# Hand-synchronised five-engine kernel for a gated, degree-normalised adjacency product and a three-layer graph network, with the next batch's matrix build interleaved into the last layer

A Trainium2 kernel in raw Bass, reviewed for correctness before it was run.

## The reference

~~~python
import numpy as np
import jax
import jax.numpy as jnp
def _softmax(x, axis=-1):
    return jax.nn.softmax(x, axis=axis)
def _gelu(x):
    return jax.nn.gelu(x, approximate=True)
def _silu(x):
    return jax.nn.silu(x)
def _sigmoid(x):
    return jax.nn.sigmoid(x)
def _layernorm(x, axis=-1, eps=1e-05):
    m = jnp.mean(x, axis=axis, keepdims=True)
    v = jnp.var(x, axis=axis, keepdims=True)
    return (x - m) / jnp.sqrt(v + eps)
def _scatter_add(tgt, idx, src, axis=0):
    return tgt.at[idx].add(src)
def _segment_sum(src, seg, n):
    return jax.ops.segment_sum(src, seg, n)
kernel_name = 'mk_adj_preln_d2_adj_r2_67130c'
def setup_inputs(seed: int=0):
    np.random.seed(seed)
    _w = jnp.asarray
    def _rec_inputs():
        import jax
        import jax.numpy as jnp
        _gk = jax.random.key(seed)
        x = -0.000929 + 1 * jax.random.normal(jax.random.fold_in(_gk, 1), (8, 2048, 64), jnp.float32)
        _a = jax.random.bernoulli(jax.random.fold_in(_gk, 2), 0.00195312, (8, 2048, 2048))
        _a = jnp.logical_or(_a, jnp.swapaxes(_a, -1, -2))
        _a = jnp.logical_or(_a, jnp.eye(2048, dtype=bool))
        _af = _a.astype(jnp.float32)
        _af = _af * jax.random.uniform(jax.random.fold_in(_gk, 3), (8, 2048, 2048), jnp.float32, 0.05, 1)
        adj = _af
        return (x, adj)
    x, adj = _rec_inputs()
    def _L0_gnn_setup():
        import jax, jax.numpy as jnp
        import numpy as np
        B, N, C, R = (4, 2048, 64, 16)
        EPS = 1e-12
        key = jax.random.key(seed)
        k_x, k_w, k_u = jax.random.split(key, 3)
        x = jax.random.normal(k_x, (B, N, C), dtype=jnp.float32)
        W = jax.random.uniform(k_w, (B, N, N), dtype=jnp.float32)
        U = 0.01 * jax.random.normal(k_u, (N, R), dtype=jnp.float32)
        w_scale = jnp.asarray(1.0, dtype=jnp.float32)
        return {'x': x, 'W': W, 'U': U, 'w_scale': w_scale}
    _L0_gnn_all = _L0_gnn_setup()
    _L0_gnn_in = {k: v for k, v in _L0_gnn_all.items() if k in ('U', 'w_scale')}
    del _L0_gnn_all
    def _L1_gnn_setup():
        import jax, jax.numpy as jnp
        import numpy as np
        B, N, D, L = (128, 325, 64, 3)
        EPS = 1e-05
        key = jax.random.key(seed)
        k = jax.random.split(key, 6)
        X = jax.random.normal(k[0], (B, N, D), dtype=jnp.float32)
        adj = jax.random.uniform(k[1], (B, N, N), dtype=jnp.float32)
        limit = float(np.sqrt(6.0 / (D + D)))
        W = jax.random.uniform(k[2], (L, D, D), minval=-limit, maxval=limit, dtype=jnp.float32)
        b = jnp.zeros((L, D), dtype=jnp.float32)
        gamma = jnp.ones((L, D), dtype=jnp.float32)
        beta = jnp.zeros((L, D), dtype=jnp.float32)
        return {'X': X, 'adj': adj, 'W': W, 'b': b, 'gamma': gamma, 'beta': beta}
    _L1_gnn_all = _L1_gnn_setup()
    _L1_gnn_in = {k: v for k, v in _L1_gnn_all.items() if k in ('W', 'b', 'gamma', 'beta')}
    del _L1_gnn_all
    return {'x': x, 'adj': adj, 'L0_gnn_U': _L0_gnn_in['U'], 'L0_gnn_w_scale': _L0_gnn_in['w_scale'], 'L1_gnn_W': _L1_gnn_in['W'], 'L1_gnn_b': _L1_gnn_in['b'], 'L1_gnn_gamma': _L1_gnn_in['gamma'], 'L1_gnn_beta': _L1_gnn_in['beta']}
def reference(x, adj, L0_gnn_U, L0_gnn_w_scale, L1_gnn_W, L1_gnn_b, L1_gnn_gamma, L1_gnn_beta):
    import jax
    import jax.numpy as jnp
    def _L0_gnn_ref(x, W, U, w_scale):
        import jax, jax.numpy as jnp
        import numpy as np
        B, N, C, R = (4, 2048, 64, 16)
        EPS = 1e-12
        Ws = 0.5 * (W + jnp.swapaxes(W, -1, -2))
        A = jax.nn.sigmoid(U @ U.T)
        K = Ws * A[None, :, :]
        deg = jnp.maximum(K.sum(axis=-1), EPS)
        d = jax.lax.rsqrt(deg)
        K = K * d[:, :, None] * d[:, None, :]
        return w_scale * jnp.einsum('bnm,bmc->bnc', K, x)
    def _L1_gnn_ref(X, adj, W, b, gamma, beta):
        import jax, jax.numpy as jnp
        import numpy as np
        B, N, D, L = (128, 325, 64, 3)
        EPS = 1e-05
        h = X
        for l in range(L):
            hw = jnp.einsum('bnd,de->bne', h, W[l])
            agg = jnp.einsum('bji,bjd->bid', adj, hw) + b[l]
            y = agg + h
            mu = jnp.mean(y, axis=-1, keepdims=True)
            var = jnp.mean(jnp.square(y - mu), axis=-1, keepdims=True)
            yn = (y - mu) * jax.lax.rsqrt(var + EPS) * gamma[l] + beta[l]
            h = jax.nn.relu(yn)
        return h
    h = jnp.maximum(_layernorm(x, axis=-1), 0.0)
    x = x + _L0_gnn_ref(h, adj, L0_gnn_U, L0_gnn_w_scale)
    h = jnp.maximum(_layernorm(x, axis=-1), 0.0)
    x = x + _L1_gnn_ref(h, adj, L1_gnn_W, L1_gnn_b, L1_gnn_gamma, L1_gnn_beta)
    return x
_drawn_inputs = setup_inputs
def setup_inputs(seed=0):
    import zlib
    import numpy as np
    out = dict(_drawn_inputs(seed))
    spreads = {'L1_gnn_b': (0.0, 0.1), 'L1_gnn_gamma': (1.0, 0.2), 'L1_gnn_beta': (0.0, 0.1)}
    factors = {'L0_gnn_U': 64.0}
    for name, (base, spread) in spreads.items():
        noise = np.random.default_rng([zlib.crc32(name.encode()), seed]).standard_normal(out[name].shape)
        drawn = base * np.exp(spread * noise) if base else spread * noise
        out[name] = jnp.asarray(drawn.astype(out[name].dtype))
    for name, factor in factors.items():
        out[name] = (out[name] * factor).astype(out[name].dtype)
    return out
~~~

## The kernel

A first version; none has passed the check yet.

The kernel keeps one batch's whole adjacency in SBUF and builds only the lower triangle of the symmetrised, sigmoid-gated matrix. It recovers the upper triangle with PE transposes while the degree-scaled product runs. The three layers reuse the resident adjacency, and each layer weight is applied after aggregation by the matmul that also turns the result back to row layout. During a batch's last layer the strips are released and reloaded and the next batch's triangle is built, so that the tensor engine stays busy. Every engine runs its own loop over batches, and counting semaphores order the engines.

~~~python
import concourse.bass as bass
from concourse import mybir
from contextlib import ExitStack
def adjacency_mixer_kernel(nc, x, adj, U, w_scale, W, bias, gamma, beta, out):
    fp32 = mybir.dt.float32
    bf16 = mybir.dt.bfloat16
    ALU = mybir.AluOpType
    ACT = mybir.ActivationFunctionType
    AX = mybir.AxisListType
    B, N, C = x.shape
    R = U.shape[1]
    L = W.shape[0]
    P = 128
    T = N // P
    CH = 512
    NC = N // CH
    TC = CH // P
    HT = T // 2
    HC = HT * C
    DEG_EPS = 1e-12
    LN_EPS = 1e-5
    BUILD = [(j, c) for j in range(T) for c in range(j // TC + 1)]
    NB = len(BUILD)
    NORMS = 4 + 2 * L
    OUTS = 2 + 2 * L
    def build_cols(j, c):
        return min((c + 1) * TC, j + 1) * P - c * CH
    def strip(j):
        return j * (j + 1) // 2 * P
    def flipped(i, c):
        return list(range(max(TC * c, i + 1), TC * (c + 1)))
    PIECES = []
    for half in range(2):
        for i in range(T):
            for c in range(half * NC // 2, (half + 1) * NC // 2):
                if TC * c <= i:
                    PIECES.append((half, i, c, False))
                if flipped(i, c):
                    PIECES.append((half, i, c, True))
    FLIPS = [(i, c) for _, i, c, turned in PIECES if turned]
    NF = len(FLIPS)
    RING = 4
    SLOTS = 2
    ctx = ExitStack()
    with ctx:
        def sb(name, shape, dt=fp32):
            return ctx.enter_context(nc.sbuf_tensor(name, shape, dt))
        def sem(name):
            return ctx.enter_context(nc.semaphore(name))
        Wt = sb("adjacency", [P, T, N])
        Kt = sb("k_lower", [P, strip(T)])
        ul = sb("u_left", [P, N], bf16)
        ur = sb("u_right", [P, N], bf16)
        xr = sb("x_residual", [P, T * C])
        hA = sb("h_a", [P, T * C])
        hB = sb("h_b", [P, T * C])
        G = sb("product_out", [P, CH])
        ident = sb("ident", [P, P])
        wl = sb("weights", [P, L, C])
        bs = sb("bias_rows", [P, L, C])
        gs = sb("gamma_rows", [P, L, C])
        be = sb("beta_rows", [P, L, C])
        ws = sb("w_scale_col", [P, 1])
        ones = sb("ones", [P, 32])
        expo = sb("minus_half", [P, T])
        rows = sb("row_sums", [P, T, NC])
        deg = sb("degree", [P, T])
        dis = sb("degree_rsqrt", [P, T])
        dout = sb("degree_out", [P, T])
        rd = sb("norm_times_degree", [P, T])
        mean = sb("mean", [P, HT])
        var = sb("variance", [P, 2, HT])
        rstd = sb("rstd", [P, 2, HT])
        KIND = 8
        cat = [Kt[:, m * T * P:(m + 1) * T * P].rearrange("p (t k) -> p t k", t=T) for m in range(2)]
        u_in = hA[:, 0:T * R].rearrange("p (t r) -> p t r", t=T)
        u_rest = [hA[:, (1 + m) * T * R:(2 + m) * T * R].rearrange("p (t r) -> p t r", t=T) for m in range(2)]
        u_part = [hB[:, m * T * R // 2:(m + 1) * T * R // 2].bitcast(bf16).rearrange("p (t r) -> p t r", t=T)
                  for m in range(3)]
        h1 = Kt[:, 0:T * C]
        turned_sb = hA[:, :].rearrange("p (s n) -> p s n", s=SLOTS)
        acc = ctx.enter_context(nc.psum_tensor("acc", [P, 2, CH], fp32))
        ring = ctx.enter_context(nc.psum_tensor("ring", [P, RING, CH], fp32))
        col = ctx.enter_context(nc.psum_tensor("column_sums", [P, CH], fp32))
        yps = ctx.enter_context(nc.psum_tensor("y_psum", [P, CH], fp32))
        w_in = [sem(f"strip_in_{j}") for j in range(T)]
        const_in = sem("const_in")
        x_in = sem("x_in")
        out_stored = sem("out_stored")
        ident_made = sem("ident_made")
        ones_made = sem("ones_made")
        u_split = sem("u_split")
        u_turned = sem("u_turned")
        u_ready = sem("u_ready")
        gate_in = sem("gate_in")
        gated = sem("gated")
        turned_in = sem("turned_in")
        summed = sem("summed")
        k_made = sem("k_made")
        cols_summed = sem("cols_summed")
        cols_out = sem("cols_out")
        cols_turned = sem("cols_turned")
        deg_made = sem("deg_made")
        dis_made = sem("dis_made")
        dh_made = sem("dh_made")
        flip_in = sem("flip_in")
        flip_out = sem("flip_out")
        flip_used = sem("flip_used")
        acc_done = sem("acc_done")
        g_out = sem("g_out")
        y_done = sem("y_done")
        centred = sem("centred")
        squared = sem("squared")
        var_made = sem("var_made")
        rstd_made = sem("rstd_made")
        h_made = sem("h_made")
        strip_free = sem("strip_free")
        result = sem("result")
        step = sem("vector_step")
        def half(ap, p):
            return ap[:, p * HC:(p + 1) * HC]
        def tiles(ap):
            return ap.rearrange("p (t c) -> p t c", c=C)
        def over_c(ap):
            return ap.unsqueeze(2).broadcast_to([P, HT, C])
        def over_t(ap):
            return ap.unsqueeze(1).broadcast_to([P, HT, C])
        reads = [h1, hA[:, :], hB[:, :]]
        writes = [hA[:, :], hB[:, :], hA[:, :]]
        block = ctx.enter_context(nc.Block())
        @block.sync
        def _(sp):
            def load_x(b):
                sp.dma_start(tiles(xr[:, :]), x[b].rearrange("(t p) c -> p t c", p=P)).then_inc(x_in, 16)
            def load_strip(b, j):
                sp.dma_start(Wt[:, j, :], adj[b, j * P:(j + 1) * P, :]).then_inc(w_in[j], 16)
            sp.dma_start(u_in, U.rearrange("(t p) r -> p t r", p=P)).then_inc(const_in, 16)
            load_strip(0, 0)
            for q in range(2):
                sp.dma_start(wl[q * C:(q + 1) * C, :, :], W.rearrange("l d e -> d l e")).then_inc(const_in, 16)
            for rows_sb, src in ((bs, bias), (gs, gamma), (be, beta)):
                sp.dma_start(rows_sb[:, :, :], src.partition_broadcast(P)).then_inc(const_in, 16)
            sp.dma_start(ws[:, :], w_scale.partition_broadcast(P)).then_inc(const_in, 16)
            load_x(0)
            for j in range(1, T):
                load_strip(0, j)
            def store(b):
                sp.wait_ge(result, 2 * b + 2)
                sp.dma_start(out[b].rearrange("(t p) c -> p t c", p=P), tiles(hA[:, :])).then_inc(out_stored, 16)
            with sp.Fori(0, B - 1) as b:
                for j in range(T):
                    if j < T - 1:
                        sp.wait_ge(strip_free, (T - 1) * b + j + 1)
                    else:
                        sp.wait_ge(acc_done, OUTS * (b + 1))
                    load_strip(b + 1, j)
                store(b)
                load_x(b + 1)
            store(B - 1)
            sp.wait_ge(out_stored, 16 * B)
        @block.tensor
        def _(pe):
            def product(bank, h, j, c):
                o = C * (c % 2)
                return nc.tensor.matmul(acc[o:o + C, bank, :], h[:, j * C:(j + 1) * C],
                                        Wt[:, j, c * CH:(c + 1) * CH], start=(j == 0), stop=(j == T - 1))
            def layer_step(b, l, j, halves=(0, 1)):
                for p in halves:
                    if j == 0:
                        pe.wait_ge(g_out, OUTS * b + 2 * l + p + 1)
                    if j % HT == 0:
                        pe.wait_ge(h_made, OUTS * b + 2 * l + j // HT + 1)
                    for c in (2 * p, 2 * p + 1):
                        m = product(p, reads[l], j, c)
                    if j == T - 1:
                        m.then_inc(acc_done, 1)
                return m
            def leave(b, n):
                pe.wait_ge(g_out, OUTS * b + n + 1)
                pe.wait_ge(var_made, NORMS * b + n + 2)
                if n == 0:
                    pe.wait_ge(deg_made, b + 1)
                for k in range(HT):
                    o = C * (k // TC)
                    rhs = ident[o:o + C, o:o + C] if n < 2 else wl[o:o + C, (n - 2) // 2, :]
                    m = nc.tensor.matmul(yps[:, k * C:(k + 1) * C],
                                         G[o:o + C, (k % TC) * P:(k % TC + 1) * P], rhs, start=True, stop=True)
                m.then_inc(y_done, 1)
            def build_unit(b, u):
                j, c = BUILD[u]
                n = build_cols(j, c)
                if not isinstance(b, int) or NB * b + u >= 2:
                    pe.wait_ge(k_made, NB * b + u - 1)
                if u == 0:
                    pe.wait_ge(flip_out, NF * b) if not isinstance(b, int) else None
                nc.tensor.matmul(ring[:, u % 2, 0:n], ul[:, j * P:(j + 1) * P], ur[:, c * CH:c * CH + n],
                                 start=True, stop=True).then_inc(gate_in, 1)
                if c == 0:
                    pe.wait_ge(w_in[j], 16 * (b + 1))
                if not isinstance(b, int) or NB * b + u >= 2:
                    pe.wait_ge(summed, NB * b + u - 1)
                for k in range(n // P):
                    m = nc.tensor.transpose(ring[:, 2 + u % 2, k * P:(k + 1) * P],
                                            Wt[:, c * TC + k, j * P:(j + 1) * P], ident[:, :])
                m.then_inc(turned_in, 1)
            def column_sums(b, u):
                j, c = BUILD[u]
                n = min(build_cols(j, c), (j - c * TC) * P)
                if n == 0:
                    return
                pe.wait_ge(k_made, NB * b + u + 1)
                m = nc.tensor.matmul(col[32 * c:32 * c + 32, 0:n], ones[:, :],
                                     Kt[:, strip(j) + c * CH:strip(j) + c * CH + n],
                                     start=(j == c * TC + 1), stop=(j == T - 1), skip_group_check=True)
                if u == NB - 1:
                    m.then_inc(cols_summed, 1)
            def build_tail(b):
                column_sums(b, NB - 2)
                column_sums(b, NB - 1)
                pe.wait_ge(cols_out, 2 * b + 2)
                pe.wait_ge(var_made, NORMS * b + 2)
                for t in range(T - 1):
                    c, k = t // TC, t % TC
                    m = nc.tensor.matmul(yps[:, t:t + 1], G[32 * c:32 * c + 1, k * P:(k + 1) * P],
                                         ones[32 * c:32 * c + 1, 0:1], start=True, stop=True)
                m.then_inc(cols_turned, 1)
            def flip(b, v):
                i, c = FLIPS[v]
                if v == 0:
                    pe.wait_ge(k_made, NB * (b + 1))
                if v >= RING:
                    pe.wait_ge(flip_out, NF * b + v - RING + 1)
                for k, j in enumerate(flipped(i, c)):
                    m = nc.tensor.transpose(ring[:, v % RING, k * P:(k + 1) * P],
                                            Kt[:, strip(j) + i * P:strip(j) + (i + 1) * P], ident[:, :])
                m.then_inc(flip_in, 1)
            def k_product(b):
                for v in range(RING - 1):
                    flip(b, v)
                pe.wait_ge(dh_made, b + 1)
                v = 0
                first = set()
                for n, (p, i, c, turned) in enumerate(PIECES):
                    o = C * (c % 2)
                    if turned:
                        if v + RING - 1 < NF:
                            flip(b, v + RING - 1)
                        pe.wait_ge(flip_out, NF * b + v + 1)
                        lo = flipped(i, c)[0] * P - c * CH
                        rhs, a, e = turned_sb[:, v % SLOTS, 0:CH - lo], lo, CH
                        v += 1
                    else:
                        a, e = 0, min(CH, (i + 1) * P - c * CH)
                        rhs = Kt[:, strip(i) + c * CH:strip(i) + c * CH + e]
                    m = nc.tensor.matmul(acc[o:o + C, p, a:e], hB[:, i * C:(i + 1) * C], rhs,
                                         start=(c not in first), stop=(i == T - 1), skip_group_check=True)
                    first.add(c)
                    if turned:
                        m.then_inc(flip_used, 1)
                    elif n + 1 == len(PIECES) or PIECES[n + 1][0] != p:
                        m.then_inc(acc_done, 1)
                    if (p, i, c) == (1, 1, NC - 1) and turned:
                        leave(b, 0)
            def full_layer(b, l):
                for j in range(T):
                    layer_step(b, l, j, (0,))
                    if j == 2:
                        leave(b, 2 * l + 1)
                for j in range(T):
                    layer_step(b, l, j, (1,))
                    if j == 2:
                        leave(b, 2 * l + 2)
            def last_layer_step(b, j):
                if j == 2:
                    for i in range(3):
                        layer_step(b, L - 1, i, (0,))
                    leave(b, 2 * L - 1)
                    for i in range(3):
                        layer_step(b, L - 1, i, (1,)).then_inc(strip_free, 1)
                elif j == T - 1:
                    layer_step(b, L - 1, j)
                elif j > 2:
                    layer_step(b, L - 1, j).then_inc(strip_free, 1)
            def window(b):
                at = 0
                u = 0
                for s in range(T):
                    lead = min(T, 4 + 3 * s // 2)
                    while at < lead:
                        last_layer_step(b, at)
                        at += 1
                    while u < NB and BUILD[u][0] == s:
                        build_unit(b + 1, u)
                        if u >= 2:
                            column_sums(b + 1, u - 2)
                        u += 1
                    if s == 9:
                        leave(b, 2 * L)
                    if s == 11:
                        leave(b, 2 * L + 1)
                build_tail(b + 1)
            pe.wait_ge(ident_made, 2)
            for m in range(2):
                pe.wait_ge(u_split, m + 1)
                for q in range(NC):
                    if m == 1:
                        pe.wait_ge(u_ready, q + 1)
                    for k in range(TC):
                        t = nc.tensor.transpose(ring[:, q, k * P:(k + 1) * P], cat[m][:, q * TC + k, :], ident[:, :])
                    t.then_inc(u_turned, 1)
            pe.wait_ge(u_ready, 2 * NC)
            pe.wait_ge(ones_made, 1)
            for u in range(NB):
                build_unit(0, u)
                if u >= 2:
                    column_sums(0, u - 2)
            build_tail(0)
            with pe.Fori(0, B - 1) as b:
                k_product(b)
                for l in range(L - 1):
                    full_layer(b, l)
                window(b)
            k_product(B - 1)
            for l in range(L - 1):
                full_layer(B - 1, l)
            for j in range(T):
                last_layer_step(B - 1, j)
            leave(B - 1, 2 * L)
            leave(B - 1, 2 * L + 1)
        @block.scalar
        def _(act):
            def gate(b, u):
                j, c = BUILD[u]
                n = build_cols(j, c)
                act.wait_ge(gate_in, NB * b + u + 1)
                nc.scalar.activation(ring[:, u % 2, 0:n], ring[:, u % 2, 0:n], ACT.Sigmoid).then_inc(gated, 1)
            def square(b, n, src):
                act.wait_ge(centred, NORMS * b + n + 1)
                nc.scalar.activation(yps[:, :], src, ACT.Square).then_inc(squared, 1)
            def product_out(b, n):
                act.wait_ge(acc_done, OUTS * b + n + 1)
                if n == 0:
                    act.wait_ge(cols_turned, b + 1)
                else:
                    act.wait_ge(y_done, OUTS * b + n)
                nc.scalar.activation(G[:, :], acc[:, n % 2, :], ACT.Copy).then_inc(g_out, 1)
            def cols_to_sbuf(b):
                act.wait_ge(cols_summed, b + 1)
                if not isinstance(b, int):
                    act.wait_ge(y_done, OUTS * b)
                nc.scalar.activation(G[0:96, :], col[0:96, :], ACT.Copy).then_inc(cols_out, 1)
                nc.scalar.activation(G[96:128, 0:CH - P], col[96:128, 0:CH - P], ACT.Copy).then_inc(cols_out, 1)
            def flip_to_sbuf(b, v):
                n = len(flipped(*FLIPS[v])) * P
                act.wait_ge(flip_in, NF * b + v + 1)
                if v == 0 and not isinstance(b, int):
                    act.wait_ge(out_stored, 16 * b)
                if v == 0 and isinstance(b, int) and b > 0:
                    act.wait_ge(out_stored, 16 * b)
                if v >= SLOTS:
                    act.wait_ge(flip_used, NF * b + v - SLOTS + 1)
                nc.scalar.activation(turned_sb[:, v % SLOTS, 0:n], ring[:, v % RING, 0:n], ACT.Copy).then_inc(flip_out, 1)
            half_flips = sum(1 for p, _, _, turned in PIECES if turned and p == 0)
            def k_and_layers(b):
                for v in range(NF):
                    if v == half_flips + 2:
                        product_out(b, 0)
                        square(b, 2, half(h1, 0))
                    flip_to_sbuf(b, v)
                product_out(b, 1)
                square(b, 3, half(h1, 1))
                for l in range(L - 1):
                    for p in range(2):
                        product_out(b, 2 + 2 * l + p)
                        square(b, 4 + 2 * l + p, half(writes[l], p))
            def last_out(b, p):
                product_out(b, 2 * L + p)
                square(b, 2 + 2 * L + p, half(writes[L - 1], p))
            for u in range(NB):
                gate(0, u)
                if u in (4, 6):
                    square(0, (u - 4) // 2, half(hB, (u - 4) // 2))
            cols_to_sbuf(0)
            with act.Fori(0, B - 1) as b:
                k_and_layers(b)
                for u in range(NB):
                    gate(b + 1, u)
                    if BUILD[u] == (9, 1):
                        product_out(b, 2 * L)
                    if BUILD[u] == (10, 1):
                        square(b, 2 + 2 * L, half(writes[L - 1], 0))
                    if BUILD[u] == (11, 1):
                        product_out(b, 2 * L + 1)
                    if BUILD[u] == (12, 1):
                        square(b, 3 + 2 * L, half(writes[L - 1], 1))
                for p in range(2):
                    square(b + 1, p, half(hB, p))
                cols_to_sbuf(b + 1)
            k_and_layers(B - 1)
            last_out(B - 1, 0)
            last_out(B - 1, 1)
        @block.gpsimd
        def _(pool):
            pool.memset(ident[:, :], 0.0).then_inc(ident_made, 1)
            pool.wait_ge(ident_made, 1)
            pool.affine_select(out=ident[:, :], in_=ident[:, :], compare_op=ALU.not_equal, fill=1.0,
                               base=0, pattern=[[-1, P]], channel_multiplier=1).then_inc(ident_made, 1)
            pool.wait_ge(ones_made, 1)
            def root(b, n):
                pool.wait_ge(var_made, NORMS * b + n + 1)
                nc.gpsimd.tensor_tensor(rstd[:, n % 2, :], var[:, n % 2, :], expo[:, 0:HT], ALU.pow).then_inc(rstd_made, 1)
            def degree_root(b):
                pool.wait_ge(deg_made, b + 1)
                nc.gpsimd.tensor_tensor(dis[:, :], deg[:, :], expo[:, :], ALU.pow).then_inc(dis_made, 1)
            with pool.Fori(0, B) as b:
                root(b, 0)
                root(b, 1)
                degree_root(b)
                for n in range(2, NORMS):
                    root(b, n)
        STEPS_BATCH = 3 * NORMS + 4 + 2 * 2 + 2 * L * 5
        @block.vector
        def _(dve):
            steps = [0]
            def link(b, instruction):
                steps[0] += 1
                instruction.then_inc(step, 1)
                dve.wait_ge(step, steps[0] + (0 if isinstance(b, int) else STEPS_BATCH * b))
            def add_transposed(b, u):
                j, c = BUILD[u]
                n = build_cols(j, c)
                at = strip(j) + c * CH
                dve.wait_ge(w_in[j], 16 * (b + 1))
                dve.wait_ge(turned_in, NB * b + u + 1)
                nc.vector.tensor_tensor(Kt[:, at:at + n], Wt[:, j, c * CH:c * CH + n], ring[:, 2 + u % 2, 0:n],
                                        ALU.add).then_inc(summed, 1)
            def times_gate(b, u):
                j, c = BUILD[u]
                n = build_cols(j, c)
                at = strip(j) + c * CH
                dve.wait_ge(summed, NB * b + u + 1)
                dve.wait_ge(gated, NB * b + u + 1)
                nc.vector.scalar_tensor_tensor(out=Kt[:, at:at + n], in0=Kt[:, at:at + n], scalar=1.0,
                                               in1=ring[:, u % 2, 0:n], op0=ALU.mult, op1=ALU.mult,
                                               accum_out=rows[:, j, c:c + 1]).then_inc(k_made, 1)
            def centre(b, n, src, dst):
                link(b, nc.vector.tensor_reduce(mean[:, :], tiles(src), AX.X, ALU.add))
                link(b, nc.vector.tensor_scalar(mean[:, :], mean[:, :], 1.0 / C, None, ALU.mult))
                nc.vector.tensor_tensor(tiles(dst), tiles(src), over_c(mean[:, :]), ALU.subtract).then_inc(centred, 1)
            def variance(b, n):
                dve.wait_ge(squared, NORMS * b + n + 1)
                link(b, nc.vector.tensor_reduce(var[:, n % 2, :], tiles(yps[:, :]), AX.X, ALU.add))
                nc.vector.tensor_scalar(var[:, n % 2, :], var[:, n % 2, :], 1.0 / C, LN_EPS, ALU.mult, ALU.add)\
                  .then_inc(var_made, 1)
            def first_norm(b, p):
                dve.wait_ge(x_in, 16 * (b + 1))
                if p == 0 and not isinstance(b, int):
                    dve.wait_ge(acc_done, OUTS * b)
                centre(b, p, half(xr, p), half(hB, p))
            def degrees(b):
                link(b, nc.vector.tensor_reduce(deg[:, :], rows[:, :, :], AX.X, ALU.add))
                dve.wait_ge(cols_turned, b + 1)
                link(b, nc.vector.tensor_tensor(deg[:, 0:T - 1], deg[:, 0:T - 1], yps[:, 0:T - 1], ALU.add))
                nc.vector.tensor_scalar(deg[:, :], deg[:, :], 0.5, DEG_EPS, ALU.mult, ALU.max).then_inc(deg_made, 1)
                dve.wait_ge(dis_made, b + 1)
                dve.wait_ge(rstd_made, NORMS * b + 2)
                link(b, nc.vector.tensor_tensor(rd[:, :], dis[:, :], rstd[:, :, :].rearrange("p a t -> p (a t)"), ALU.mult))
                link(b, nc.vector.tensor_scalar(dout[:, :], dis[:, :], ws[:, 0:1], 0.5, ALU.mult, ALU.mult))
                nc.vector.scalar_tensor_tensor(out=tiles(hB[:, :]), in0=tiles(hB[:, :]), scalar=0.0,
                                               in1=rd[:, :].unsqueeze(2).broadcast_to([P, T, C]),
                                               op0=ALU.max, op1=ALU.mult).then_inc(dh_made, 1)
            def first_residual(b, p):
                dve.wait_ge(y_done, OUTS * b + p + 1)
                ys, xs, hs = tiles(yps[:, :]), half(xr, p), half(h1, p)
                link(b, nc.vector.tensor_tensor(ys, ys, over_c(dout[:, p * HT:(p + 1) * HT]), ALU.mult))
                link(b, nc.vector.tensor_tensor(xs, yps[:, :], xs, ALU.add))
                centre(b, 2 + p, xs, hs)
            def first_relu(b, p):
                hs = half(h1, p)
                dve.wait_ge(rstd_made, NORMS * b + 3 + p)
                nc.vector.scalar_tensor_tensor(out=tiles(hs), in0=tiles(hs), scalar=0.0,
                                               in1=over_c(rstd[:, p, :]), op0=ALU.max, op1=ALU.mult).then_inc(h_made, 1)
            def layer_residual(b, l, p):
                src, dst = half(reads[l], p), half(writes[l], p)
                dve.wait_ge(y_done, OUTS * b + 3 + 2 * l + p)
                link(b, nc.vector.tensor_tensor(dst, yps[:, :], src, ALU.add))
                link(b, nc.vector.tensor_tensor(tiles(dst), tiles(dst), over_t(bs[:, l, :]), ALU.add))
                centre(b, 4 + 2 * l + p, dst, dst)
            def layer_relu(b, l, p):
                dst = half(writes[l], p)
                dve.wait_ge(rstd_made, NORMS * b + 5 + 2 * l + p)
                link(b, nc.vector.tensor_tensor(tiles(dst), tiles(dst), over_c(rstd[:, p, :]), ALU.mult))
                link(b, nc.vector.tensor_tensor(tiles(dst), tiles(dst), over_t(gs[:, l, :]), ALU.mult))
                link(b, nc.vector.tensor_tensor(tiles(dst), tiles(dst), over_t(be[:, l, :]), ALU.add))
                if l < L - 1:
                    nc.vector.tensor_scalar(dst, dst, 0.0, None, ALU.max).then_inc(h_made, 1)
                else:
                    nc.vector.scalar_tensor_tensor(out=dst, in0=dst, scalar=0.0, in1=half(xr, p),
                                                   op0=ALU.max, op1=ALU.add).then_inc(result, 1)
            def norms_to_layers(b):
                for p in range(2):
                    first_residual(b, p)
                    variance(b, 2 + p)
                    first_relu(b, p)
                for l in range(L - 1):
                    for p in range(2):
                        layer_residual(b, l, p)
                        variance(b, 4 + 2 * l + p)
                        layer_relu(b, l, p)
            dve.wait_ge(const_in, 16)
            parts_l = (0, 0, 1, 1, 0, 2, 1, 2)
            parts_r = (0, 1, 0, 1, 2, 0, 2, 1)
            nc.vector.memset(expo[:, :], -0.5)
            nc.vector.memset(rows[:, :, :], 0.0)
            nc.vector.memset(ones[:, :], 1.0).then_inc(ones_made, 1)
            rest = u_in
            for m in range(3):
                link(0, nc.vector.tensor_copy(u_part[m], rest))
                if m < 2:
                    link(0, nc.vector.tensor_tensor(u_rest[m], rest, u_part[m], ALU.subtract))
                    rest = u_rest[m]
            for side, parts in enumerate((parts_l, parts_r)):
                for q, m in enumerate(parts):
                    i = nc.vector.tensor_copy(cat[side][:, :, q * R:(q + 1) * R], u_part[m])
                i.then_inc(u_split, 1)
            for side, dst in enumerate((ul, ur)):
                for q in range(NC):
                    dve.wait_ge(u_turned, side * NC + q + 1)
                    nc.vector.tensor_copy(dst[:, q * CH:(q + 1) * CH], ring[:, q, :]).then_inc(u_ready, 1)
            dve.wait_ge(const_in, 16 * 7)
            for u in range(NB + 1):
                if u < NB:
                    add_transposed(0, u)
                if u >= 1:
                    times_gate(0, u - 1)
                if u in (3, 5):
                    first_norm(0, (u - 3) // 2)
                if u in (6, 8):
                    variance(0, (u - 6) // 2)
            degrees(0)
            before = steps[0]
            with dve.Fori(0, B - 1) as b:
                norms_to_layers(b)
                for u in range(NB + 1):
                    if u < NB:
                        add_transposed(b + 1, u)
                    if u >= 1:
                        times_gate(b + 1, u - 1)
                    at = BUILD[u] if u < NB else None
                    if at == (10, 0):
                        layer_residual(b, L - 1, 0)
                    if at == (10, 2):
                        variance(b, 2 + 2 * L)
                    if at == (11, 1):
                        layer_relu(b, L - 1, 0)
                    if at == (12, 0):
                        layer_residual(b, L - 1, 1)
                    if at == (12, 2):
                        variance(b, 3 + 2 * L)
                    if at == (13, 0):
                        layer_relu(b, L - 1, 1)
                for p in range(2):
                    first_norm(b + 1, p)
                    variance(b + 1, p)
                degrees(b + 1)
                assert steps[0] - before == STEPS_BATCH, (steps[0] - before)
            steps[0] = before + STEPS_BATCH * (B - 1)
            norms_to_layers(B - 1)
            for p in range(2):
                layer_residual(B - 1, L - 1, p)
                variance(B - 1, 2 + 2 * L + p)
                layer_relu(B - 1, L - 1, p)
_INS = ["x", "adj", "L0_gnn_U", "L0_gnn_w_scale", "L1_gnn_W", "L1_gnn_b", "L1_gnn_gamma", "L1_gnn_beta"]
def kernel(**inputs):
    import numpy as _np
    import concourse.bacc as _bacc
    from concourse import mybir as _mybir
    from concourse.bass_utils import run_bass_kernel_spmd as _run
    nc = _bacc.Bacc("TRN2", target_bir_lowering=False, num_devices=1, dynamic_dma_scratch_size=1024)
    arrays, args = {}, []
    for name in _INS:
        a = _np.ascontiguousarray(inputs[name])
        if a.ndim == 0:
            a = a.reshape(1)
        arrays[f"in_{name}_dram"] = a
        args.append(nc.dram_tensor(f"in_{name}_dram", a.shape, _mybir.dt.from_np(a.dtype), kind="ExternalInput").ap())
    shape = inputs["x"].shape
    args.append(nc.dram_tensor("out_dram", shape, _mybir.dt.float32, kind="ExternalOutput").ap())
    adjacency_mixer_kernel(nc, *args)
    r = _run(nc, [arrays], core_ids=[0])
    return r.results[0]["out_dram"]
~~~

## The check

The check is the build for the chip, then a run in the instruction-level simulator with its race detector on. The run must end, and the outputs must be finite and agree with the reference within bounds. The ways it can end:

A. it passes
B. a data race: two accesses to the same memory (SBUF, PSUM or DRAM) that nothing orders, a PSUM bank conflict among them
C. a semaphore race: a wait that different increments can meet, or an increment or clear that is not ordered with a wait and can change what the wait sees
D. deadlock or hang: instructions wait on each other for ever, whether the build finds the cycle, the simulator stops, or the run times out
E. NaN or inf turns up in an output or on the way
F. wrong values: finite, but they differ from the reference by more than the check allows
G. a read of memory that was never written or still holds another tile's data, or an access out of bounds
H. the build refuses the kernel: no space, an operand or instruction that the hardware rules do not allow, or a check of the builder such as low-precision accumulation
I. the chip stops the program with an error

## The review, before the run

**Space and shapes.** SBUF comes to about 227.7 KB per partition: `Wt` 131072, `Kt` 69632, and about 27 KB for the rest. That fits 224 KiB less the 1024-byte DMA scratch. PSUM is 2+4+1+1 = 8 banks. `NB` is 40 and `NF` is 36. The triangle indexing, `flipped`, the three-part bf16 split of U and the order (adjᵀh)W all agree with the reference.

**Accumulation bits.** In `column_sums` and `k_product` the first matmul of each chunk clears the bank for its own quadrants. Later, wider writes overwrite where the bit is clear. Safe.

**Ring banks.** The PE waits `k_made >= NB*b+u-1` and `summed >= NB*b+u-1`, which is exactly unit u-2. Flips wait for all of `k_made`, and the next build waits for all of `flip_out`. Safe.

**`yps`, prologue.** This bank deserves the least trust. It is the scratch for ACT's squares, and DVE's `variance` reads it.
- DVE runs `first_norm` at u = 3 and 5, and `variance` at u = 6 and 8.
- ACT runs `square(0, 0)` after gate 4 and `square(0, 1)` after gate 6.
- `square(0, 1)` waits only for `centred >= 2`, which DVE raises at u = 5. `variance(0, 0)` reads `yps` later, at u = 6.
- Gate 6 needs `gate_in >= 7`. The PE raises that after `k_made >= 5`, which DVE also reaches at u = 5.
- No wait on ACT covers the read at u = 6. ACT's write of all of `yps` and DVE's `tensor_reduce` of it are therefore unordered.
- The likely timing is bad too. DVE must first get `turned_in >= 7`, which the PE raises after `gate_in` 7, so half 1's squares can land before half 0's are summed.
- Both engines are also on one PSUM bank. The Trainium skill's PSUM page treats such an overlap as a collision.

In the steady loop `first_norm` and `variance` alternate, so `centred` for half 1 follows the read of half 0. Only the prologue separates them this way.

**`rows`, prologue.** `times_gate(0, 39)` writes `rows[:, 15, 3]` through `accum_out`. `degrees(0)` then starts with `tensor_reduce(deg, rows)` and no wait between them. The skill's VectorE page says the drain does not make a same-engine read-after-write safe. In later batches the links in `first_norm` cover this.

**`const_in`.** DVE waits for 16 while six more DMAs that increment the same semaphore may be in flight. The skill's DMA page warns that such a partial count can mix transfers. If the detector does not accept one queue's order, this wait is reported before anything else.

**Counts over trips.** `g_out`, `y_done` and `acc_done` rise 8 per batch and `var_made` rises 10. These match. Two counts do not:
- `link(b + 1, ...)` waits for `steps[0] + STEPS_BATCH * (b + 1)`, but at that point in trip b the count is only `steps[0] + STEPS_BATCH * b`. DVE would wait for 68 steps that it has yet to issue, at the first `first_norm(b + 1, 0)`.
- `h_made` rises 6 per batch: two from `first_relu` and four from `layer_relu`. `layer_step` waits for `OUTS * b + ...`, which is 8 per batch. Batch 1 would need 9 and have 7.

Either one hangs the run, but only at the end of trip 0 or later. The `yps` conflict comes at build unit 6, before the batch loop starts.

**Other orderings.** `G` is handed over by `y_done`, `cols_turned` and `g_out`. `hA` is protected by `out_stored`. `cat` inside `Kt` is released by `u_turned`. All safe. No other read of unwritten memory was found, and the numerics look fine.

The run should be stopped by the unordered `yps` access first, with the hangs behind it.

Chances: A 0.01, B 0.58, C 0.15, D 0.18, E 0.01, F 0.01, G 0.01, H 0.04, I 0.01

Forecast: B

## The result

The version failed with a semaphore race.

~~~text
SemaphoreRace: DVE (I-3074) waits for semaphore $116 const_in >= 16, which can be met by SP (I-52) (incremented it to 16) and also by SP (I-58) (incremented it to 96): on hardware the wait may pass after either.
~~~

## The repair

A later version passed the same check. Against the failing version:

~~~diff
--- before.py
+++ after.py
@@ -56,7 +56,7 @@
         hB = sb("h_b", [P, T * C])
         G = sb("product_out", [P, CH])
         ident = sb("ident", [P, P])
-        wl = sb("weights", [P, L, C])
+        wl = sb("weights_twice", [P, L, 2 * C])
         bs = sb("bias_rows", [P, L, C])
         gs = sb("gamma_rows", [P, L, C])
         be = sb("beta_rows", [P, L, C])
@@ -84,9 +84,11 @@
         col = ctx.enter_context(nc.psum_tensor("column_sums", [P, CH], fp32))
         yps = ctx.enter_context(nc.psum_tensor("y_psum", [P, CH], fp32))
         w_in = [sem(f"strip_in_{j}") for j in range(T)]
+        u_loaded = sem("u_loaded")
         const_in = sem("const_in")
         x_in = sem("x_in")
         out_stored = sem("out_stored")
+        wl_zeroed = sem("wl_zeroed")
         ident_made = sem("ident_made")
         ones_made = sem("ones_made")
         u_split = sem("u_split")
@@ -134,10 +136,11 @@
                 sp.dma_start(tiles(xr[:, :]), x[b].rearrange("(t p) c -> p t c", p=P)).then_inc(x_in, 16)
             def load_strip(b, j):
                 sp.dma_start(Wt[:, j, :], adj[b, j * P:(j + 1) * P, :]).then_inc(w_in[j], 16)
-            sp.dma_start(u_in, U.rearrange("(t p) r -> p t r", p=P)).then_inc(const_in, 16)
+            sp.dma_start(u_in, U.rearrange("(t p) r -> p t r", p=P)).then_inc(u_loaded, 16)
             load_strip(0, 0)
             for q in range(2):
-                sp.dma_start(wl[q * C:(q + 1) * C, :, :], W.rearrange("l d e -> d l e")).then_inc(const_in, 16)
+                sp.wait_ge(wl_zeroed, 1)
+                sp.dma_start(wl[q * C:(q + 1) * C, :, q * C:(q + 1) * C], W.rearrange("l d e -> d l e")).then_inc(const_in, 16)
             for rows_sb, src in ((bs, bias), (gs, gamma), (be, beta)):
                 sp.dma_start(rows_sb[:, :, :], src.partition_broadcast(P)).then_inc(const_in, 16)
             sp.dma_start(ws[:, :], w_scale.partition_broadcast(P)).then_inc(const_in, 16)
@@ -169,7 +172,7 @@
                     if j == 0:
                         pe.wait_ge(g_out, OUTS * b + 2 * l + p + 1)
                     if j % HT == 0:
-                        pe.wait_ge(h_made, OUTS * b + 2 * l + j // HT + 1)
+                        pe.wait_ge(h_made, 2 * L * b + 2 * l + j // HT + 1)
                     for c in (2 * p, 2 * p + 1):
                         m = product(p, reads[l], j, c)
                     if j == T - 1:
@@ -180,11 +183,10 @@
                 pe.wait_ge(var_made, NORMS * b + n + 2)
                 if n == 0:
                     pe.wait_ge(deg_made, b + 1)
-                for k in range(HT):
-                    o = C * (k // TC)
-                    rhs = ident[o:o + C, o:o + C] if n < 2 else wl[o:o + C, (n - 2) // 2, :]
-                    m = nc.tensor.matmul(yps[:, k * C:(k + 1) * C],
-                                         G[o:o + C, (k % TC) * P:(k % TC + 1) * P], rhs, start=True, stop=True)
+                rhs = ident[:, :] if n < 2 else wl[:, (n - 2) // 2, :]
+                by_chunk = yps[:, :].rearrange("p (a k c) -> p a k c", a=2, c=C)
+                for k in range(TC):
+                    m = nc.tensor.matmul(by_chunk[:, :, k, :], G[:, k * P:(k + 1) * P], rhs, start=True, stop=True)
                 m.then_inc(y_done, 1)
             def build_unit(b, u):
                 j, c = BUILD[u]
@@ -219,10 +221,11 @@
                 column_sums(b, NB - 1)
                 pe.wait_ge(cols_out, 2 * b + 2)
                 pe.wait_ge(var_made, NORMS * b + 2)
-                for t in range(T - 1):
-                    c, k = t // TC, t % TC
-                    m = nc.tensor.matmul(yps[:, t:t + 1], G[32 * c:32 * c + 1, k * P:(k + 1) * P],
-                                         ones[32 * c:32 * c + 1, 0:1], start=True, stop=True)
+                by_chunk = yps[:, 0:T].rearrange("p (c k) -> p c k", k=TC)
+                for k in range(TC):
+                    n = NC if k < TC - 1 else NC - 1
+                    m = nc.tensor.matmul(by_chunk[:, 0:n, k], G[0:32 * n, k * P:(k + 1) * P],
+                                         ident[0:32 * n, 0:32 * (n - 1) + 1:32], start=True, stop=True)
                 m.then_inc(cols_turned, 1)
             def flip(b, v):
                 i, c = FLIPS[v]
@@ -336,6 +339,8 @@
                 nc.scalar.activation(ring[:, u % 2, 0:n], ring[:, u % 2, 0:n], ACT.Sigmoid).then_inc(gated, 1)
             def square(b, n, src):
                 act.wait_ge(centred, NORMS * b + n + 1)
+                if n or not isinstance(b, int):
+                    act.wait_ge(var_made, NORMS * b + n)
                 nc.scalar.activation(yps[:, :], src, ACT.Square).then_inc(squared, 1)
             def product_out(b, n):
                 act.wait_ge(acc_done, OUTS * b + n + 1)
@@ -365,6 +370,7 @@
                 for v in range(NF):
                     if v == half_flips + 2:
                         product_out(b, 0)
+                    if v == half_flips + 8:
                         square(b, 2, half(h1, 0))
                     flip_to_sbuf(b, v)
                 product_out(b, 1)
@@ -401,6 +407,7 @@
             last_out(B - 1, 1)
         @block.gpsimd
         def _(pool):
+            pool.memset(wl[:, :, :], 0.0).then_inc(wl_zeroed, 1)
             pool.memset(ident[:, :], 0.0).then_inc(ident_made, 1)
             pool.wait_ge(ident_made, 1)
             pool.affine_select(out=ident[:, :], in_=ident[:, :], compare_op=ALU.not_equal, fill=1.0,
@@ -422,10 +429,11 @@
         @block.vector
         def _(dve):
             steps = [0]
-            def link(b, instruction):
+            steps_before = [0]
+            def link(instruction):
                 steps[0] += 1
                 instruction.then_inc(step, 1)
-                dve.wait_ge(step, steps[0] + (0 if isinstance(b, int) else STEPS_BATCH * b))
+                dve.wait_ge(step, steps[0] + steps_before[0])
             def add_transposed(b, u):
                 j, c = BUILD[u]
                 n = build_cols(j, c)
@@ -444,12 +452,12 @@
                                                in1=ring[:, u % 2, 0:n], op0=ALU.mult, op1=ALU.mult,
                                                accum_out=rows[:, j, c:c + 1]).then_inc(k_made, 1)
             def centre(b, n, src, dst):
-                link(b, nc.vector.tensor_reduce(mean[:, :], tiles(src), AX.X, ALU.add))
-                link(b, nc.vector.tensor_scalar(mean[:, :], mean[:, :], 1.0 / C, None, ALU.mult))
+                link(nc.vector.tensor_reduce(mean[:, :], tiles(src), AX.X, ALU.add))
+                link(nc.vector.tensor_scalar(mean[:, :], mean[:, :], 1.0 / C, None, ALU.mult))
                 nc.vector.tensor_tensor(tiles(dst), tiles(src), over_c(mean[:, :]), ALU.subtract).then_inc(centred, 1)
             def variance(b, n):
                 dve.wait_ge(squared, NORMS * b + n + 1)
-                link(b, nc.vector.tensor_reduce(var[:, n % 2, :], tiles(yps[:, :]), AX.X, ALU.add))
+                link(nc.vector.tensor_reduce(var[:, n % 2, :], tiles(yps[:, :]), AX.X, ALU.add))
                 nc.vector.tensor_scalar(var[:, n % 2, :], var[:, n % 2, :], 1.0 / C, LN_EPS, ALU.mult, ALU.add)\
                   .then_inc(var_made, 1)
             def first_norm(b, p):
@@ -458,22 +466,23 @@
                     dve.wait_ge(acc_done, OUTS * b)
                 centre(b, p, half(xr, p), half(hB, p))
             def degrees(b):
-                link(b, nc.vector.tensor_reduce(deg[:, :], rows[:, :, :], AX.X, ALU.add))
+                dve.wait_ge(k_made, NB * (b + 1))
+                link(nc.vector.tensor_reduce(deg[:, :], rows[:, :, :], AX.X, ALU.add))
                 dve.wait_ge(cols_turned, b + 1)
-                link(b, nc.vector.tensor_tensor(deg[:, 0:T - 1], deg[:, 0:T - 1], yps[:, 0:T - 1], ALU.add))
+                link(nc.vector.tensor_tensor(deg[:, 0:T - 1], deg[:, 0:T - 1], yps[:, 0:T - 1], ALU.add))
                 nc.vector.tensor_scalar(deg[:, :], deg[:, :], 0.5, DEG_EPS, ALU.mult, ALU.max).then_inc(deg_made, 1)
                 dve.wait_ge(dis_made, b + 1)
                 dve.wait_ge(rstd_made, NORMS * b + 2)
-                link(b, nc.vector.tensor_tensor(rd[:, :], dis[:, :], rstd[:, :, :].rearrange("p a t -> p (a t)"), ALU.mult))
-                link(b, nc.vector.tensor_scalar(dout[:, :], dis[:, :], ws[:, 0:1], 0.5, ALU.mult, ALU.mult))
+                link(nc.vector.tensor_tensor(rd[:, :], dis[:, :], rstd[:, :, :].rearrange("p a t -> p (a t)"), ALU.mult))
+                link(nc.vector.tensor_scalar(dout[:, :], dis[:, :], ws[:, 0:1], 0.5, ALU.mult, ALU.mult))
                 nc.vector.scalar_tensor_tensor(out=tiles(hB[:, :]), in0=tiles(hB[:, :]), scalar=0.0,
                                                in1=rd[:, :].unsqueeze(2).broadcast_to([P, T, C]),
                                                op0=ALU.max, op1=ALU.mult).then_inc(dh_made, 1)
             def first_residual(b, p):
                 dve.wait_ge(y_done, OUTS * b + p + 1)
                 ys, xs, hs = tiles(yps[:, :]), half(xr, p), half(h1, p)
-                link(b, nc.vector.tensor_tensor(ys, ys, over_c(dout[:, p * HT:(p + 1) * HT]), ALU.mult))
-                link(b, nc.vector.tensor_tensor(xs, yps[:, :], xs, ALU.add))
+                link(nc.vector.tensor_tensor(ys, ys, over_c(dout[:, p * HT:(p + 1) * HT]), ALU.mult))
+                link(nc.vector.tensor_tensor(xs, yps[:, :], xs, ALU.add))
                 centre(b, 2 + p, xs, hs)
             def first_relu(b, p):
                 hs = half(h1, p)
@@ -483,15 +492,15 @@
             def layer_residual(b, l, p):
                 src, dst = half(reads[l], p), half(writes[l], p)
                 dve.wait_ge(y_done, OUTS * b + 3 + 2 * l + p)
-                link(b, nc.vector.tensor_tensor(dst, yps[:, :], src, ALU.add))
-                link(b, nc.vector.tensor_tensor(tiles(dst), tiles(dst), over_t(bs[:, l, :]), ALU.add))
+                link(nc.vector.tensor_tensor(dst, yps[:, :], src, ALU.add))
+                link(nc.vector.tensor_tensor(tiles(dst), tiles(dst), over_t(bs[:, l, :]), ALU.add))
                 centre(b, 4 + 2 * l + p, dst, dst)
             def layer_relu(b, l, p):
                 dst = half(writes[l], p)
                 dve.wait_ge(rstd_made, NORMS * b + 5 + 2 * l + p)
-                link(b, nc.vector.tensor_tensor(tiles(dst), tiles(dst), over_c(rstd[:, p, :]), ALU.mult))
-                link(b, nc.vector.tensor_tensor(tiles(dst), tiles(dst), over_t(gs[:, l, :]), ALU.mult))
-                link(b, nc.vector.tensor_tensor(tiles(dst), tiles(dst), over_t(be[:, l, :]), ALU.add))
+                link(nc.vector.tensor_tensor(tiles(dst), tiles(dst), over_c(rstd[:, p, :]), ALU.mult))
+                link(nc.vector.tensor_tensor(tiles(dst), tiles(dst), over_t(gs[:, l, :]), ALU.mult))
+                link(nc.vector.tensor_tensor(tiles(dst), tiles(dst), over_t(be[:, l, :]), ALU.add))
                 if l < L - 1:
                     nc.vector.tensor_scalar(dst, dst, 0.0, None, ALU.max).then_inc(h_made, 1)
                 else:
@@ -507,7 +516,7 @@
                         layer_residual(b, l, p)
                         variance(b, 4 + 2 * l + p)
                         layer_relu(b, l, p)
-            dve.wait_ge(const_in, 16)
+            dve.wait_ge(u_loaded, 16)
             parts_l = (0, 0, 1, 1, 0, 2, 1, 2)
             parts_r = (0, 1, 0, 1, 2, 0, 2, 1)
             nc.vector.memset(expo[:, :], -0.5)
@@ -515,9 +524,9 @@
             nc.vector.memset(ones[:, :], 1.0).then_inc(ones_made, 1)
             rest = u_in
             for m in range(3):
-                link(0, nc.vector.tensor_copy(u_part[m], rest))
+                link(nc.vector.tensor_copy(u_part[m], rest))
                 if m < 2:
-                    link(0, nc.vector.tensor_tensor(u_rest[m], rest, u_part[m], ALU.subtract))
+                    link(nc.vector.tensor_tensor(u_rest[m], rest, u_part[m], ALU.subtract))
                     rest = u_rest[m]
             for side, parts in enumerate((parts_l, parts_r)):
                 for q, m in enumerate(parts):
@@ -527,7 +536,7 @@
                 for q in range(NC):
                     dve.wait_ge(u_turned, side * NC + q + 1)
                     nc.vector.tensor_copy(dst[:, q * CH:(q + 1) * CH], ring[:, q, :]).then_inc(u_ready, 1)
-            dve.wait_ge(const_in, 16 * 7)
+            dve.wait_ge(const_in, 16 * 6)
             for u in range(NB + 1):
                 if u < NB:
                     add_transposed(0, u)
@@ -540,6 +549,7 @@
             degrees(0)
             before = steps[0]
             with dve.Fori(0, B - 1) as b:
+                steps_before[0] = STEPS_BATCH * b
                 norms_to_layers(b)
                 for u in range(NB + 1):
                     if u < NB:
@@ -564,7 +574,7 @@
                     variance(b + 1, p)
                 degrees(b + 1)
                 assert steps[0] - before == STEPS_BATCH, (steps[0] - before)
-            steps[0] = before + STEPS_BATCH * (B - 1)
+            steps_before[0] = STEPS_BATCH * (B - 2)
             norms_to_layers(B - 1)
             for p in range(2):
                 layer_residual(B - 1, L - 1, p)
@@ -576,7 +586,7 @@
     import concourse.bacc as _bacc
     from concourse import mybir as _mybir
     from concourse.bass_utils import run_bass_kernel_spmd as _run
-    nc = _bacc.Bacc("TRN2", target_bir_lowering=False, num_devices=1, dynamic_dma_scratch_size=1024)
+    nc = _bacc.Bacc("TRN2", target_bir_lowering=False, num_devices=1, dynamic_dma_scratch_size=512)
     arrays, args = {}, []
     for name in _INS:
         a = _np.ascontiguousarray(inputs[name])
~~~

## Which parts matter

Each of these was run through the same check:

- only the part of the repair at lines 59 to 140 (from `wl = sb("weights", [P, L, C])`) of the failing version: was refused by the build ("AssertionError: ran out of SBUF while allocating tensor degree_out (dt.float32[128, 16]); need 64B, have 0B (base=229344, top=229344) /   line 592, in kernel: adjacency_mixer_kernel(nc, *args) /   line 69, in adjacency_mixer_kernel: dout = sb("degree_out", [P, T])")
- only the part of the repair at lines 172 to 339 (from `pe.wait_ge(h_made, OUTS * b + 2 * l + j // HT + 1)`) of the failing version: was refused by the build ("AssertionError: matmul output free dimension mismatch: expected 64 (rhs free dimension), but got 128 /   line 161, in adjacency_mixer_kernel: @block.tensor /   line 321, in _: full_layer(b, l)")
- the repair without its part at lines 172 to 339 (from `pe.wait_ge(h_made, OUTS * b + 2 * l + j // HT + 1)`) of the failing version: was refused by the build ("AssertionError: matmul output free dimension mismatch: expected 128 (rhs free dimension), but got 64 /   line 164, in adjacency_mixer_kernel: @block.tensor /   line 324, in _: full_layer(b, l)")
- the repair without its part at lines 530 to 579 (from `dve.wait_ge(const_in, 16 * 7)`) of the failing version: was refused by the build ("AssertionError: ran out of SBUF while allocating tensor degree_out (dt.float32[128, 16]); need 64B, have 0B (base=229344, top=229344) /   line 598, in kernel: adjacency_mixer_kernel(nc, *args) /   line 69, in adjacency_mixer_kernel: dout = sb("degree_out", [P, T])")

## Why

**The fault.** Seven SP transfers increment `const_in` by 16 each: U, the two halves of `wl`, `bs`, `gs`, `be` and `ws`. SP issues them with no wait between them, so all seven can be in flight together and the total is 112. DVE's program begins with `dve.wait_ge(const_in, 16)`, which is meant to say that `u_in` has landed.

The semaphore counts arrivals and does not say whose they are. The value 16 is one seventh of the total, so it identifies U only if U's sixteen increments come before all the others. No line makes that so.

**How the message arises.** In code order U takes the count to 16, the `wl` halves to 32 and 48, `bs` to 64, `gs` to 80 and `be` to 96. That fits I-52 being the U load and I-58 the `be` load, with `load_strip(0, 0)` taking I-53. These identities are counted from the code; the message does not name the transfers. It reports two different increments that can satisfy one wait. Why it picks the one to 96 out of the later ones is not shown.

The other wait on this semaphore, `dve.wait_ge(const_in, 16 * 7)`, asks for the full total. It can be met only when all seven transfers are done, and the message does not concern it.

**What removes it.** Four changed lines belong together:
- `u_loaded = sem("u_loaded")`, with the U transfer now ending in `.then_inc(u_loaded, 16)`.
- `dve.wait_ge(u_loaded, 16)` in place of the early wait.
- `dve.wait_ge(const_in, 16 * 6)`, because six transfers remain on `const_in`.

Now `u_loaded` is incremented by one transfer in the whole program, and `const_in` is waited on only at its full total. This is a cure, because neither wait can be met before all the data it stands for has landed.

**What has nothing to do with this message.** The remaining changes serve other purposes:
- `square` now waits on `var_made`.
- `degrees` now waits on `k_made`.
- `h_made` is counted in `2 * L * b`.
- `steps_before` replaces the trip argument of `link`.
- `square(b, 2, ...)` moves to `half_flips + 8`.
- The matmuls of `leave` and `build_tail` contract over 128 rows (96 in the last one of `build_tail`), with the zero-padded `weights_twice` behind the layer ones.

**What the part runs decide.** All four were refused by the build, so none of them reached the simulator. They show two couplings. The wider `wl` does not fit without the scratch cut to 512 bytes. The wider `wl` and the new `leave` need each other, since the matmul's free sizes must agree. No run isolates the `u_loaded` lines.

A repair of this fault alone is the four lines above, with `wl` left as it was (not run); raising the early wait to `16 * 7` would be shorter still, but would make DVE wait for all seven transfers (not run). Neither would be likely to pass the whole check, because the `link` and `h_made` counts still look like hangs by arithmetic. Which later failure would come next is not settled.

## On a chip

Yes, it can do harm. The DMA page that the review cites says that each transfer's engines increment separately as their data lands, and that transfers in flight on one semaphore can fill the count before the first has fully landed. DVE could then split a partly stale `u_in`, which would make `ul` and `ur`, and so every batch's gate, wrong; no chip run is shown.

## The review in hindsight

The review found the cause but chose another letter. It wrote: "If the detector does not accept one queue's order, this wait is reported before anything else." That condition was left open, although the page it cited gives no completion order between transfers of one issuing engine. The wait is also the first in DVE's program, ahead of the `yps` overlap at build unit 6. Seven increments against a wait for 16, with no SP wait between them, was enough to forecast C.

The review was also incomplete further on. It said of the hangs that "Either one hangs the run, but only at the end of trip 0 or later." There is an earlier one in `k_and_layers`. `half_flips` is 10, so ACT, after copying flips 0 to 11 of batch 0, comes to `square(b, 2, half(h1, 0))` before `flip_to_sbuf(b, 12)`. In `k_product`, PE waits for `flip_out` of 13 and then 14 before it reaches `leave(b, 0)`. ACT's `square` needs `centred` from DVE, which needs `y_done` from that `leave`, while PE needs the copies that ACT has not issued. The repair moves `square` to `half_flips + 8`. No run shows this hang.

The `yps`, `rows`, `link` and `h_made` findings each match a change in the repair, but no run above confirms them.

## What to carry to other kernels

For each semaphore, list every DMA that increments it and every value that is waited for. A wait below the total of transfers in flight together does not identify any one of them, even when one engine issued them in order. Data that is needed early can have its own semaphore, or its wait can ask for the full total; in either case check which other increments of that semaphore can be in flight at the wait. When a transfer moves to another semaphore, lower the remaining total as well.
